# GRU state update rewritten as an interleaved scan, with output-weight quantisation moved ahead of the time loop

A Trainium2 kernel in raw Bass, reviewed for correctness before it was run.

## The reference

~~~python
import numpy as np
import jax
import jax.numpy as jnp
def _softmax(x, axis=-1):
    return jax.nn.softmax(x, axis=axis)
def _gelu(x):
    return jax.nn.gelu(x, approximate=True)
def _silu(x):
    return jax.nn.silu(x)
def _sigmoid(x):
    return jax.nn.sigmoid(x)
def _layernorm(x, axis=-1, eps=1e-05):
    m = jnp.mean(x, axis=axis, keepdims=True)
    v = jnp.var(x, axis=axis, keepdims=True)
    return (x - m) / jnp.sqrt(v + eps)
def _scatter_add(tgt, idx, src, axis=0):
    return tgt.at[idx].add(src)
def _segment_sum(src, seg, n):
    return jax.ops.segment_sum(src, seg, n)
kernel_name = 'mk_adaln_ffn_d1_seqx_r8_dcd929'
def setup_inputs(seed: int=0):
    np.random.seed(seed)
    _w = jnp.asarray
    def _rec_inputs():
        import jax
        import jax.numpy as jnp
        _rk = jax.random.key(seed)
        x = -1.394e-06 + 0.9999 * jax.random.normal(jax.random.fold_in(_rk, 1), (32, 32, 256), jnp.float32)
        _lenS = 32 - jax.random.randint(jax.random.fold_in(_rk, 7), (32,), 0, max(1, 32 // 4) + 1, jnp.int32)
        _lenS2 = 32 - jax.random.randint(jax.random.fold_in(_rk, 8), (32,), 0, max(1, 32 // 4) + 1, jnp.int32)
        cond_2048 = -0.00499425 + 1.0058 * jax.random.normal(jax.random.fold_in(_rk, 11), (32, 256), jnp.float32)
        return (x, cond_2048)
    x, cond_2048 = _rec_inputs()
    def _L0_cond_setup():
        import jax, jax.numpy as jnp
        import numpy as np
        B, T, D = (16, 128, 256)
        key = jax.random.key(seed)
        k0, k1, k2, k3 = jax.random.split(key, 4)
        scale = 1.0 / np.sqrt(D)
        return {'initial_state': jax.random.normal(k0, (B, D), jnp.float32), 'inputs': jax.random.normal(k1, (B, T, D), jnp.float32), 'W_ih': jax.random.normal(k2, (D, 3 * D), jnp.float32) * scale, 'W_hh': jax.random.normal(k3, (D, 3 * D), jnp.float32) * scale, 'b_ih': jnp.zeros((3 * D,), jnp.float32), 'b_hh': jnp.zeros((3 * D,), jnp.float32)}
    _L0_cond_all = _L0_cond_setup()
    _L0_cond_in = {k: v for k, v in _L0_cond_all.items() if k in ('W_ih', 'W_hh', 'b_ih', 'b_hh')}
    del _L0_cond_all
    def _L0_ffn_setup():
        import jax, jax.numpy as jnp
        import numpy as np
        B, S, D_IN, D_OUT = (4, 256, 256, 256)
        EPS = 1e-10
        key = jax.random.key(seed)
        kx, kw, kb = jax.random.split(key, 3)
        x = jax.random.normal(kx, (B, S, D_IN), dtype=jnp.float32)
        weight = jax.random.normal(kw, (D_OUT, D_IN), dtype=jnp.float32) * 0.02
        bias = jax.random.normal(kb, (D_OUT,), dtype=jnp.float32) * 0.02
        return {'x': x, 'weight': weight, 'bias': bias}
    _L0_ffn_all = _L0_ffn_setup()
    _L0_ffn_in = {k: v for k, v in _L0_ffn_all.items() if k in ('weight', 'bias')}
    del _L0_ffn_all
    return {'x': x, 'cond_2048': cond_2048, 'L0_cond_W_ih': _L0_cond_in['W_ih'], 'L0_cond_W_hh': _L0_cond_in['W_hh'], 'L0_cond_b_ih': _L0_cond_in['b_ih'], 'L0_cond_b_hh': _L0_cond_in['b_hh'], 'L0_ffn_weight': _L0_ffn_in['weight'], 'L0_ffn_bias': _L0_ffn_in['bias']}
def reference(x, cond_2048, L0_cond_W_ih, L0_cond_W_hh, L0_cond_b_ih, L0_cond_b_hh, L0_ffn_weight, L0_ffn_bias):
    import jax
    import jax.numpy as jnp
    def _L0_cond_ref(initial_state, inputs, W_ih, W_hh, b_ih, b_hh):
        import jax, jax.numpy as jnp
        import numpy as np
        B, T, D = (16, 128, 256)
        def cell(h, x):
            gi = x @ W_ih + b_ih
            gh = h @ W_hh + b_hh
            i_r, i_z, i_n = jnp.split(gi, 3, axis=-1)
            h_r, h_z, h_n = jnp.split(gh, 3, axis=-1)
            r = jax.nn.sigmoid(i_r + h_r)
            z = jax.nn.sigmoid(i_z + h_z)
            n = jnp.tanh(i_n + r * h_n)
            h_new = (1.0 - z) * n + z * h
            return (h_new, h_new)
        xs = jnp.swapaxes(inputs, 0, 1)
        _, hs = jax.lax.scan(cell, initial_state, xs)
        return jnp.swapaxes(hs, 0, 1)
    def _L0_ffn_ref(x, weight, bias):
        import jax, jax.numpy as jnp
        import numpy as np
        B, S, D_IN, D_OUT = (4, 256, 256, 256)
        EPS = 1e-10
        scale = jnp.mean(jnp.abs(weight))
        w_t = jnp.clip(jnp.round(weight / (scale + EPS)), -1.0, 1.0)
        w_ste = weight + jax.lax.stop_gradient(w_t * scale - weight)
        return jnp.einsum('bsi,oi->bso', x, w_ste) + bias
    x = x + _L0_ffn_ref(_L0_cond_ref(cond_2048, x, L0_cond_W_ih, L0_cond_W_hh, L0_cond_b_ih, L0_cond_b_hh), L0_ffn_weight, L0_ffn_bias)
    return x
_drawn_inputs = setup_inputs
def setup_inputs(seed=0):
    import zlib
    import numpy as np
    out = dict(_drawn_inputs(seed))
    spreads = {'L0_cond_b_ih': (0.0, 0.558), 'L0_cond_b_hh': (0.0, 0.8)}
    factors = {'L0_ffn_bias': 2.782}
    for name, (base, spread) in spreads.items():
        noise = np.random.default_rng([zlib.crc32(name.encode()), seed]).standard_normal(out[name].shape)
        drawn = base * np.exp(spread * noise) if base else spread * noise
        out[name] = jnp.asarray(drawn.astype(out[name].dtype))
    for name, factor in factors.items():
        out[name] = (out[name] * factor).astype(out[name].dtype)
    return out
~~~

## The kernel before

This version passed the check below.

~~~python
from contextlib import ExitStack
import concourse.bass as bass
from concourse import mybir
F32 = mybir.dt.float32
ALU = mybir.AluOpType
ACT = mybir.ActivationFunctionType
P = 128
B, T, D = 32, 32, 256
BLOCKS = P // B
BW = D // BLOCKS
HALVES = 2
HW = BW // HALVES
GATES = 3
GROUP = BLOCKS
GROUPS = T // GROUP
RING = 2 * GROUP
LOOPS = T // RING - 2
EPS = 1e-10
WARM_UP = 7
def gru_projection_kernel(nc, xT, x_rows, h0, w_ih, w_hh, gate_biases, w_out, b_out, y_rows):
    with ExitStack() as ctx:
        def sb(name, shape):
            return ctx.enter_context(nc.sbuf_tensor(name, shape, F32))
        def pb(name, width):
            return ctx.enter_context(nc.psum_tensor(name, [P, 512], F32))[:, 0:width]
        def sem(name):
            return ctx.enter_context(nc.semaphore(name))
        wi = sb("wi", [P, HALVES, BLOCKS, GATES * BW])
        wh = sb("wh", [P, HALVES, BLOCKS, GATES * BW])
        wt = sb("wt", [P, HALVES, D])
        w_pos = sb("w_pos", [P, HALVES, D])
        w_neg = sb("w_neg", [P, HALVES, D])
        w_abs = sb("w_abs", [P, HALVES, D])
        x_in = sb("x_in", [P, RING, HALVES, B])
        x_res = sb("x_res", [P, 2, D])
        y = sb("y", [P, 2, D])
        h_init = sb("h_init", [P, 2, BW])
        h = sb("h", [P, BW])
        hT = sb("hT", [P, HALVES, RING, B])
        biases = sb("biases", [P, 6, BW])
        gate_bias = sb("gate_bias", [P, GATES, BW])
        inputs = sb("inputs", [P, 2, 4, BW])
        out_bias = sb("out_bias", [P, D])
        zeros = sb("zeros", [P, D])
        ones = sb("ones", [P, P])
        r = sb("r", [P, BW])
        z = sb("z", [P, BW])
        u = sb("u", [P, BW])
        n = sb("n", [P, BW])
        rhn = sb("rhn", [P, BW])
        n_pre = sb("n_pre", [P, BW])
        zh = sb("zh", [P, BW])
        un = sb("un", [P, BW])
        abs_sum = sb("abs_sum", [P, 1])
        scale = sb("scale", [P, 1])
        above = sb("above", [P, 1])
        below = sb("below", [P, 1])
        table = sb("table", [P, 1])
        ps_rh = [pb(f"ps_rh{i}", 2 * BW) for i in range(2)]
        ps_z = [pb(f"ps_z{i}", BW) for i in range(2)]
        ps_in = pb("ps_in", GATES * BW)
        ps_y = [pb(f"ps_y{i}", D) for i in range(2)]
        ps_sum = pb("ps_sum", D)
        s_x = [sem(f"s_x{i}") for i in range(2)]
        s_res = [sem(f"s_res{i}") for i in range(2)]
        s_wi = sem("s_wi")
        s_wh = sem("s_wh")
        s_wo = sem("s_wo")
        s_h0 = sem("s_h0")
        s_bias = sem("s_bias")
        s_obias = sem("s_obias")
        s_stored = sem("s_stored")
        s_const = sem("s_const")
        s_flags = sem("s_flags")
        s_gbias = sem("s_gbias")
        s_gi = sem("s_gi")
        s_inputs = sem("s_inputs")
        s_seedz = sem("s_seedz")
        s_seedrh = sem("s_seedrh")
        s_yseed = sem("s_yseed")
        s_rh = sem("s_rh")
        s_zp = sem("s_zp")
        s_r = sem("s_r")
        s_u = sem("s_u")
        s_n = sem("s_n")
        s_rhn = sem("s_rhn")
        s_npre = sem("s_npre")
        s_un = sem("s_un")
        s_h = sem("s_h")
        s_hT = sem("s_hT")
        s_yp = sem("s_yp")
        s_y = sem("s_y")
        s_wt = sem("s_wt")
        s_abs = sem("s_abs")
        s_sum = sem("s_sum")
        block = ctx.enter_context(nc.Block())
        def known_below(t, bound):
            return isinstance(t, int) and t < bound
        @block.sync
        def _(sp):
            def load_x(g, slot):
                sp.dma_start(x_in[:, slot * GROUP:(slot + 1) * GROUP, :, :].rearrange("p t c b -> p (t c b)"),
                             xT[:, bass.ds(g * GROUP * BW, GROUP * BW)]).then_inc(s_x[slot], 16)
            def load_residual(g, slot):
                sp.dma_start(x_res[:, slot, :], x_rows[bass.ds(g * P, P), :]).then_inc(s_res[slot], 16)
            def store(g, slot):
                sp.dma_start(y_rows[bass.ds(g * P, P), :], y[:, slot, :]).then_inc(s_stored, 16)
            load_x(0, 0)
            for c in range(HALVES):
                sp.dma_start(wi[:, c].rearrange("p j n -> p (j n)"), w_ih[:, c, :]).then_inc(s_wi, 16)
            for c in range(HALVES):
                sp.dma_start(wh[:, c].rearrange("p j n -> p (j n)"), w_hh[:, c, :]).then_inc(s_wh, 16)
            load_x(1, 1)
            def period(g, slot, first=False, last=False):
                if not first:
                    sp.wait_ge(s_y, g - 1)
                    store(g - 2, slot)
                if not last:
                    sp.wait_ge(s_gi, (g + 1) * GROUP)
                    load_x(g + 2, slot)
                if not first:
                    sp.wait_ge(s_stored, 16 * (g - 1))
                load_residual(g, slot)
            for g in range(2):
                period(g, g, first=True)
            with sp.Fori(1, GROUPS // 2 - 1) as i:
                for slot in range(2):
                    period(2 * i + slot, slot)
            for g in range(GROUPS - 2, GROUPS):
                period(g, g % 2, last=True)
            for g in range(GROUPS - 2, GROUPS):
                sp.wait_ge(s_y, g + 1)
                store(g, g % 2)
            sp.wait_ge(s_stored, 16 * GROUPS)
        @block.gpsimd
        def _(pool):
            pool.dma_start(wt[:, :, :], w_out).then_inc(s_wo, 16)
            pool.dma_start(out_bias[:, :], b_out.to_broadcast([P, D])).then_inc(s_obias, 16)
        @block.scalar
        def _(act):
            act.dma_start(biases[:, :, :].rearrange("p g e -> p (g e)"),
                          gate_biases.to_broadcast([BLOCKS, B, 6 * BW])).then_inc(s_bias, 16)
            act.dma_start(h_init[:, :, :], h0).then_inc(s_h0, 16)
            act.wait_ge(s_const, 1)
            act.activation(table[:, :], zeros[:, 0:1], ACT.Sigmoid)
            def seed_z(s):
                act.activation(ps_z[s % 2], inputs[:, s % 2, 2, :], ACT.Copy).then_inc(s_seedz, 1)
            def seed_rh(s):
                act.activation(ps_rh[s % 2], inputs[:, s % 2, 0:2, :].rearrange("p g e -> p (g e)"),
                               ACT.Copy).then_inc(s_seedrh, 1)
            def seed_y(slot):
                act.activation(ps_y[slot], out_bias[:, :], ACT.Copy).then_inc(s_yseed, 1)
            def step(t, s):
                seeds = not (isinstance(t, int) and t == T - 1)
                if s % GROUP == 0 and not known_below(t, GROUP):
                    seed_y((s // GROUP + 1) % 2)
                if seeds:
                    act.wait_ge(s_inputs, t + 2)
                    if not known_below(t, 1):
                        act.wait_ge(s_u, t)
                    seed_z(s + 1)
                act.wait_ge(s_rh, t + 1)
                act.activation(r[:, :], ps_rh[s % 2][:, BW:2 * BW], ACT.Sigmoid).then_inc(s_r, 1)
                if seeds:
                    seed_rh(s + 1)
                act.wait_ge(s_zp, t + 1)
                act.activation(z[:, :], ps_z[s % 2], ACT.Sigmoid)
                act.activation(u[:, :], ps_z[s % 2], ACT.Sigmoid, scale=-1.0).then_inc(s_u, 1)
                for c in range(HALVES):
                    act.wait_ge(s_npre, HALVES * t + c + 1)
                    act.activation(n[:, c * HW:(c + 1) * HW], n_pre[:, c * HW:(c + 1) * HW],
                                   ACT.Tanh).then_inc(s_n, 1)
            act.wait_ge(s_flags, 1)
            act.wait_ge(s_inputs, 1)
            seed_z(0)
            seed_rh(0)
            for t in range(RING):
                step(t, t)
                if t == 0:
                    act.wait_ge(s_wo, 16)
                    act.activation(w_abs[:, :, :], wt[:, :, :], ACT.Abs, accum_out=abs_sum[:, :]).then_inc(s_abs, 1)
                    act.wait_ge(s_obias, 16)
            with act.Fori(1, LOOPS + 1) as i:
                for k in range(RING):
                    step(RING * i + k, k)
            for t in range(T - RING, T):
                step(t, t % RING)
            seed_y((GROUPS - 1) % 2)
        @block.tensor
        def _(pe):
            def tiles(bank, stationary, w, c0, c1, start=False, stop=True, seeded=True):
                for j in range(BLOCKS):
                    done = pe.matmul(bank[j * B:(j + 1) * B, :], stationary, w[:, j, c0:c1],
                                     start=start, stop=stop, tile_position=(0, j * B), skip_group_check=seeded)
                return done
            def input_product(t, s, rounds):
                if s % GROUP == 0:
                    pe.wait_ge(s_x[s // GROUP % 2], 16 * (rounds + 1))
                if not known_below(t, 1):
                    pe.wait_ge(s_inputs, t)
                for c in range(HALVES):
                    done = tiles(ps_in, x_in[:, s % RING, c, :], wi[:, c], 0, GATES * BW,
                                 start=c == 0, stop=c == 1, seeded=False)
                done.then_inc(s_gi, 1)
            def hidden_product(t, s):
                for c in range(HALVES):
                    pe.wait_ge(s_hT, HALVES * t + c + 1)
                    if c == 0:
                        pe.wait_ge(s_seedrh, t + 1)
                    done = tiles(ps_rh[s % 2], hT[:, c, s % RING, :], wh[:, c], 0, 2 * BW)
                done.then_inc(s_rh, 1)
                pe.wait_ge(s_seedz, t + 1)
                for c in range(HALVES):
                    done = tiles(ps_z[s % 2], hT[:, c, s % RING, :], wh[:, c], 2 * BW, 3 * BW)
                done.then_inc(s_zp, 1)
            def project(slot, c, half):
                cols = slice(half * D // 2, (half + 1) * D // 2)
                for q in range(GROUP):
                    done = pe.matmul(ps_y[slot][q * B:(q + 1) * B, cols], hT[:, c, (slot * GROUP + q + 1) % RING, :],
                                     wt[:, c, cols], start=False, stop=True, tile_position=(0, q * B),
                                     skip_group_check=True)
                return done
            def step(t, s, rounds):
                hidden_product(t, s)
                if not (isinstance(t, int) and t >= T - 2):
                    input_product(t + 2, (s + 2) % RING, rounds + (s + 2) // RING)
                if not known_below(t, GROUP):
                    piece = s % GROUP
                    if piece == 0:
                        pe.wait_ge(s_yseed, 2 * rounds + s // GROUP)
                        if isinstance(t, int) and t == GROUP:
                            pe.wait_ge(s_wt, 8)
                    done = project((s // GROUP + 1) % 2, piece % HALVES, piece // HALVES)
                    if piece == GROUP - 1:
                        done.then_inc(s_yp, 1)
            pe.wait_ge(s_const, 1)
            for _ in range(WARM_UP):
                pe.matmul(ps_sum, zeros[:, 0:P], zeros[:, :], start=True, stop=True)
            for bank in ps_rh + ps_z + ps_y:
                for j in range(BLOCKS):
                    done = pe.matmul(bank[j * B:(j + 1) * B, :], zeros[:, 0:B], zeros[:, 0:bank.shape[1]],
                                     start=True, stop=True, tile_position=(0, j * B))
            done.then_inc(s_flags, 1)
            pe.wait_ge(s_wi, 16 * HALVES)
            input_product(0, 0, 0)
            input_product(1, 1, 0)
            pe.wait_ge(s_wh, 16 * HALVES)
            for t in range(RING):
                step(t, t, 0)
                if t == 0:
                    pe.wait_ge(s_abs, 1)
                    pe.wait_ge(s_const, 2)
                    pe.matmul(ps_sum[:, 0:1], ones[:, :], abs_sum[:, :], start=True, stop=True).then_inc(s_sum, 1)
            with pe.Fori(1, LOOPS + 1) as i:
                for k in range(RING):
                    step(RING * i + k, k, i)
            for t in range(T - RING, T):
                step(t, t % RING, t // RING)
            pe.wait_ge(s_yseed, GROUPS)
            for c in range(HALVES):
                pe.wait_ge(s_hT, HALVES * T + c + 1)
                for half in range(2):
                    done = project((GROUPS - 1) % 2, c, half)
            done.then_inc(s_yp, 1)
        @block.vector
        def _(dve):
            halves = [slice(c * HW, (c + 1) * HW) for c in range(HALVES)]
            def take_inputs(t, s):
                dve.wait_ge(s_gi, t + 1)
                if not known_below(t, 2):
                    dve.wait_ge(s_seedrh, t - 1)
                dve.tensor_tensor(inputs[:, s % 2, 1:4, :].rearrange("p g e -> p (g e)"), ps_in,
                                  gate_bias[:, :, :].rearrange("p g e -> p (g e)"), ALU.add).then_inc(s_inputs, 1)
            def read_out(g, rounds, slot):
                dve.wait_ge(s_yp, g + 1)
                dve.wait_ge(s_res[slot], 16 * (rounds + 1))
                dve.tensor_tensor(y[:, slot, :], ps_y[slot], x_res[:, slot, :], ALU.add).then_inc(s_y, 1)
            def step(t, s, rounds):
                if not (isinstance(t, int) and t == T - 1):
                    take_inputs(t + 1, s + 1)
                if s % GROUP == 0 and not known_below(t, RING):
                    read_out(2 * rounds + s // GROUP - 2, rounds - 1, s // GROUP)
                dve.wait_ge(s_r, t + 1)
                for c, half in enumerate(halves):
                    dve.tensor_tensor(rhn[:, half], ps_rh[s % 2][:, half], r[:, half], ALU.mult).then_inc(s_rhn, 1)
                for c, half in enumerate(halves):
                    dve.wait_ge(s_rhn, HALVES * t + c + 1)
                    dve.tensor_tensor(n_pre[:, half], inputs[:, s % 2, 3, half], rhn[:, half], ALU.add).then_inc(s_npre, 1)
                dve.wait_ge(s_u, t + 1)
                old = h_init[:, 0, :] if known_below(t, 1) else h[:, :]
                dve.tensor_tensor(zh[:, :], z[:, :], old, ALU.mult)
                for c, half in enumerate(halves):
                    dve.wait_ge(s_n, HALVES * t + c + 1)
                    dve.tensor_tensor(un[:, half], u[:, half], n[:, half], ALU.mult).then_inc(s_un, 1)
                for c, half in enumerate(halves):
                    dve.wait_ge(s_un, HALVES * t + c + 1)
                    dve.tensor_tensor(h[:, half], un[:, half], zh[:, half], ALU.add).then_inc(s_h, 1)
                for c, half in enumerate(halves):
                    dve.wait_ge(s_h, HALVES * t + c + 1)
                    dve.transpose(hT[:, c, (s + 1) % RING, :], h[:, half]).then_inc(s_hT, 1)
            def prepare_w_out(t):
                if t == 1:
                    dve.wait_ge(s_sum, 1)
                    dve.tensor_scalar(scale[:, :], ps_sum[:, 0:1], 1.0 / (D * D), None, ALU.mult).then_inc(s_wt, 1)
                    dve.wait_ge(s_wt, 1)
                    dve.tensor_scalar(above[:, :], scale[:, :], EPS, 0.5, ALU.add, ALU.mult).then_inc(s_wt, 1)
                    dve.wait_ge(s_wt, 2)
                    dve.tensor_scalar(below[:, :], above[:, :], -1.0, None, ALU.mult).then_inc(s_wt, 1)
                    dve.tensor_scalar(w_pos[:, :, :], wt[:, :, :], above[:, :], scale[:, :], ALU.is_gt, ALU.mult).then_inc(s_wt, 1)
                if t == 2:
                    dve.wait_ge(s_wt, 3)
                    dve.tensor_scalar(w_neg[:, :, :], wt[:, :, :], below[:, :], scale[:, :], ALU.is_lt, ALU.mult).then_inc(s_wt, 1)
                    dve.wait_ge(s_wt, 5)
                    dve.tensor_tensor(w_pos[:, :, :], w_pos[:, :, :], w_neg[:, :, :], ALU.subtract).then_inc(s_wt, 1)
                if t == 3:
                    dve.wait_ge(s_wt, 6)
                    dve.tensor_tensor(w_neg[:, :, :], w_pos[:, :, :], wt[:, :, :], ALU.subtract).then_inc(s_wt, 1)
                    dve.wait_ge(s_wt, 7)
                    dve.tensor_tensor(wt[:, :, :], wt[:, :, :], w_neg[:, :, :], ALU.add).then_inc(s_wt, 1)
            dve.memset(zeros[:, :], 0.0).then_inc(s_const, 1)
            dve.memset(ones[:, :], 1.0).then_inc(s_const, 1)
            dve.wait_ge(s_bias, 16)
            dve.tensor_tensor(gate_bias[:, 0:2, :], biases[:, 0:2, :], biases[:, 3:5, :], ALU.add).then_inc(s_gbias, 1)
            dve.tensor_copy(gate_bias[:, 2, :], biases[:, 2, :]).then_inc(s_gbias, 1)
            for i in range(2):
                dve.tensor_copy(inputs[:, i, 0, :], biases[:, 5, :]).then_inc(s_gbias, 1)
            dve.wait_ge(s_h0, 16)
            for c in range(HALVES):
                dve.tensor_copy(hT[:, c, 0, :], h_init[:, 1, c * B:(c + 1) * B]).then_inc(s_hT, 1)
            dve.wait_ge(s_gbias, 4)
            take_inputs(0, 0)
            for t in range(RING):
                step(t, t, 0)
                prepare_w_out(t)
            with dve.Fori(1, LOOPS + 1) as i:
                for k in range(RING):
                    step(RING * i + k, k, i)
            for t in range(T - RING, T):
                step(t, t % RING, t // RING)
            for g in range(GROUPS - 2, GROUPS):
                read_out(g, g // 2, g % 2)
def _transposed(rows):
    rows = rows.reshape(BLOCKS, HALVES, HW, *rows.shape[1:])
    return rows.transpose(0, 2, 1, *range(3, rows.ndim)).reshape(P, HALVES, *rows.shape[3:])
def _by_block(w, order):
    w = w.reshape(*w.shape[:-1], GATES, BLOCKS, BW)[..., order, :, :]
    return w.swapaxes(-3, -2).reshape(*w.shape[:-3], GATES * D)
def kernel(x, cond_2048, L0_cond_W_ih, L0_cond_W_hh, L0_cond_b_ih, L0_cond_b_hh, L0_ffn_weight, L0_ffn_bias):
    import concourse.bacc as bacc
    import numpy as np
    from concourse.bass_utils import run_bass_kernel_spmd
    x, h0, w_ih, w_hh, b_ih, b_hh, w_out, b_out = (
        np.asarray(a) for a in (x, cond_2048, L0_cond_W_ih, L0_cond_W_hh, L0_cond_b_ih, L0_cond_b_hh,
                                L0_ffn_weight, L0_ffn_bias))
    r, z, n = range(GATES)
    packed_h0 = h0.reshape(B, BLOCKS, BW).swapaxes(0, 1).reshape(P, 1, BW)
    transposed_h0 = _transposed(h0.T).reshape(P, 1, BW)
    laid_out = {
        "xT": _transposed(x.transpose(2, 1, 0)).swapaxes(1, 2).reshape(P, T * BW),
        "x_rows": x.swapaxes(0, 1).reshape(T * B, D),
        "h0": np.concatenate([packed_h0, transposed_h0], axis=1),
        "w_ih": _by_block(_transposed(w_ih), [r, z, n]),
        "w_hh": _by_block(_transposed(w_hh), [n, r, z]),
        "gate_biases": np.concatenate([_by_block(b, [r, z, n]).reshape(BLOCKS, 1, GATES * BW) for b in (b_ih, b_hh)], axis=2),
        "w_out": _transposed(w_out.T),
        "b_out": b_out.reshape(1, D),
    }
    nc = bacc.Bacc("TRN2", target_bir_lowering=False, num_devices=1)
    arrays, args = {}, []
    for name, a in laid_out.items():
        arrays[name] = np.ascontiguousarray(a)
        args.append(nc.dram_tensor(name, a.shape, mybir.dt.from_np(a.dtype), kind="ExternalInput").ap())
    y_rows = nc.dram_tensor("y_rows", (T * B, D), F32, kind="ExternalOutput").ap()
    gru_projection_kernel(nc, *args, y_rows)
    got = run_bass_kernel_spmd(nc, [arrays], core_ids=[0]).results[0]["y_rows"]
    return np.ascontiguousarray(np.asarray(got).reshape(T, B, D).swapaxes(0, 1))
~~~

## The change

The change shortens the serial chain of each GRU step. The multiply and the add that formed the new state become one `tensor_tensor_scan` per half over interleaved pairs: a zero factor loads n, then u*n + z*h lands in the odd slot. The ternary quantisation of the output weights moves out of the first four steps into the start-up, with fewer passes through `scalar_tensor_tensor`. Tensor-engine warm-up now fills the wait for the input weights and uses the `ps_in` bank.

~~~diff
--- before.py
+++ after.py
@@ -15,9 +15,9 @@
 GROUPS = T // GROUP
 RING = 2 * GROUP
 LOOPS = T // RING - 2
 EPS = 1e-10
-WARM_UP = 7
+WARM_UP = 6, 0
 def gru_projection_kernel(nc, xT, x_rows, h0, w_ih, w_hh, gate_biases, w_out, b_out, y_rows):
     with ExitStack() as ctx:
         def sb(name, shape):
             return ctx.enter_context(nc.sbuf_tensor(name, shape, F32))
@@ -34,9 +34,11 @@
         x_in = sb("x_in", [P, RING, HALVES, B])
         x_res = sb("x_res", [P, 2, D])
         y = sb("y", [P, 2, D])
         h_init = sb("h_init", [P, 2, BW])
-        h = sb("h", [P, BW])
+        factors = sb("factors", [P, BW, 2])
+        addends = sb("addends", [P, BW, 2])
+        states = sb("states", [P, BW, 2])
         hT = sb("hT", [P, HALVES, RING, B])
         biases = sb("biases", [P, 6, BW])
         gate_bias = sb("gate_bias", [P, GATES, BW])
         inputs = sb("inputs", [P, 2, 4, BW])
@@ -44,24 +46,21 @@
         zeros = sb("zeros", [P, D])
         ones = sb("ones", [P, P])
         r = sb("r", [P, BW])
         z = sb("z", [P, BW])
-        u = sb("u", [P, BW])
-        n = sb("n", [P, BW])
         rhn = sb("rhn", [P, BW])
         n_pre = sb("n_pre", [P, BW])
-        zh = sb("zh", [P, BW])
-        un = sb("un", [P, BW])
         abs_sum = sb("abs_sum", [P, 1])
         scale = sb("scale", [P, 1])
         above = sb("above", [P, 1])
         below = sb("below", [P, 1])
+        minus_scale = sb("minus_scale", [P, 1])
         table = sb("table", [P, 1])
         ps_rh = [pb(f"ps_rh{i}", 2 * BW) for i in range(2)]
         ps_z = [pb(f"ps_z{i}", BW) for i in range(2)]
         ps_in = pb("ps_in", GATES * BW)
         ps_y = [pb(f"ps_y{i}", D) for i in range(2)]
-        ps_sum = pb("ps_sum", D)
+        ps_sum = pb("ps_sum", 1)
         s_x = [sem(f"s_x{i}") for i in range(2)]
         s_res = [sem(f"s_res{i}") for i in range(2)]
         s_wi = sem("s_wi")
         s_wh = sem("s_wh")
@@ -84,9 +83,9 @@
         s_u = sem("s_u")
         s_n = sem("s_n")
         s_rhn = sem("s_rhn")
         s_npre = sem("s_npre")
-        s_un = sem("s_un")
+        s_zh = sem("s_zh")
         s_h = sem("s_h")
         s_hT = sem("s_hT")
         s_yp = sem("s_yp")
         s_y = sem("s_y")
@@ -152,8 +151,10 @@
                 act.activation(ps_y[slot], out_bias[:, :], ACT.Copy).then_inc(s_yseed, 1)
             def step(t, s):
                 seeds = not (isinstance(t, int) and t == T - 1)
                 if s % GROUP == 0 and not known_below(t, GROUP):
+                    if known_below(t, RING):
+                        act.wait_ge(s_obias, 16)
                     seed_y((s // GROUP + 1) % 2)
                 if seeds:
                     act.wait_ge(s_inputs, t + 2)
                     if not known_below(t, 1):
@@ -164,23 +165,21 @@
                 if seeds:
                     seed_rh(s + 1)
                 act.wait_ge(s_zp, t + 1)
                 act.activation(z[:, :], ps_z[s % 2], ACT.Sigmoid)
-                act.activation(u[:, :], ps_z[s % 2], ACT.Sigmoid, scale=-1.0).then_inc(s_u, 1)
+                act.activation(factors[:, :, 1], ps_z[s % 2], ACT.Sigmoid, scale=-1.0).then_inc(s_u, 1)
                 for c in range(HALVES):
                     act.wait_ge(s_npre, HALVES * t + c + 1)
-                    act.activation(n[:, c * HW:(c + 1) * HW], n_pre[:, c * HW:(c + 1) * HW],
+                    act.activation(addends[:, c * HW:(c + 1) * HW, 0], n_pre[:, c * HW:(c + 1) * HW],
                                    ACT.Tanh).then_inc(s_n, 1)
+            act.wait_ge(s_wo, 16)
+            act.activation(w_abs[:, :, :], wt[:, :, :], ACT.Abs, accum_out=abs_sum[:, :]).then_inc(s_abs, 1)
             act.wait_ge(s_flags, 1)
             act.wait_ge(s_inputs, 1)
             seed_z(0)
             seed_rh(0)
             for t in range(RING):
                 step(t, t)
-                if t == 0:
-                    act.wait_ge(s_wo, 16)
-                    act.activation(w_abs[:, :, :], wt[:, :, :], ACT.Abs, accum_out=abs_sum[:, :]).then_inc(s_abs, 1)
-                    act.wait_ge(s_obias, 16)
             with act.Fori(1, LOOPS + 1) as i:
                 for k in range(RING):
                     step(RING * i + k, k)
             for t in range(T - RING, T):
@@ -233,25 +232,27 @@
                     done = project((s // GROUP + 1) % 2, piece % HALVES, piece // HALVES)
                     if piece == GROUP - 1:
                         done.then_inc(s_yp, 1)
             pe.wait_ge(s_const, 1)
-            for _ in range(WARM_UP):
-                pe.matmul(ps_sum, zeros[:, 0:P], zeros[:, :], start=True, stop=True)
             for bank in ps_rh + ps_z + ps_y:
                 for j in range(BLOCKS):
                     done = pe.matmul(bank[j * B:(j + 1) * B, :], zeros[:, 0:B], zeros[:, 0:bank.shape[1]],
                                      start=True, stop=True, tile_position=(0, j * B))
             done.then_inc(s_flags, 1)
+            def keep_warm(times):
+                for _ in range(times):
+                    pe.matmul(ps_in[:, 0:P], zeros[:, 0:P], zeros[:, 0:P], start=True, stop=True)
+            pe.wait_ge(s_const, 2)
+            pe.wait_ge(s_abs, 1)
+            pe.matmul(ps_sum, ones[:, :], abs_sum[:, :], start=True, stop=True).then_inc(s_sum, 1)
+            keep_warm(WARM_UP[0])
             pe.wait_ge(s_wi, 16 * HALVES)
             input_product(0, 0, 0)
+            keep_warm(WARM_UP[1])
             input_product(1, 1, 0)
             pe.wait_ge(s_wh, 16 * HALVES)
             for t in range(RING):
                 step(t, t, 0)
-                if t == 0:
-                    pe.wait_ge(s_abs, 1)
-                    pe.wait_ge(s_const, 2)
-                    pe.matmul(ps_sum[:, 0:1], ones[:, :], abs_sum[:, :], start=True, stop=True).then_inc(s_sum, 1)
             with pe.Fori(1, LOOPS + 1) as i:
                 for k in range(RING):
                     step(RING * i + k, k, i)
             for t in range(T - RING, T):
@@ -286,53 +287,51 @@
                 for c, half in enumerate(halves):
                     dve.wait_ge(s_rhn, HALVES * t + c + 1)
                     dve.tensor_tensor(n_pre[:, half], inputs[:, s % 2, 3, half], rhn[:, half], ALU.add).then_inc(s_npre, 1)
                 dve.wait_ge(s_u, t + 1)
-                old = h_init[:, 0, :] if known_below(t, 1) else h[:, :]
-                dve.tensor_tensor(zh[:, :], z[:, :], old, ALU.mult)
+                old = h_init[:, 0, :] if known_below(t, 1) else states[:, :, 1]
+                dve.tensor_tensor(addends[:, :, 1], z[:, :], old, ALU.mult).then_inc(s_zh, 1)
                 for c, half in enumerate(halves):
                     dve.wait_ge(s_n, HALVES * t + c + 1)
-                    dve.tensor_tensor(un[:, half], u[:, half], n[:, half], ALU.mult).then_inc(s_un, 1)
-                for c, half in enumerate(halves):
-                    dve.wait_ge(s_un, HALVES * t + c + 1)
-                    dve.tensor_tensor(h[:, half], un[:, half], zh[:, half], ALU.add).then_inc(s_h, 1)
+                    if c == 0:
+                        dve.wait_ge(s_zh, t + 1)
+                    pairs = [a[:, half, :].rearrange("p e k -> p (e k)") for a in (states, factors, addends)]
+                    dve.tensor_tensor_scan(*pairs, 0.0, ALU.mult, ALU.add).then_inc(s_h, 1)
                 for c, half in enumerate(halves):
                     dve.wait_ge(s_h, HALVES * t + c + 1)
-                    dve.transpose(hT[:, c, (s + 1) % RING, :], h[:, half]).then_inc(s_hT, 1)
-            def prepare_w_out(t):
-                if t == 1:
-                    dve.wait_ge(s_sum, 1)
-                    dve.tensor_scalar(scale[:, :], ps_sum[:, 0:1], 1.0 / (D * D), None, ALU.mult).then_inc(s_wt, 1)
-                    dve.wait_ge(s_wt, 1)
-                    dve.tensor_scalar(above[:, :], scale[:, :], EPS, 0.5, ALU.add, ALU.mult).then_inc(s_wt, 1)
-                    dve.wait_ge(s_wt, 2)
-                    dve.tensor_scalar(below[:, :], above[:, :], -1.0, None, ALU.mult).then_inc(s_wt, 1)
-                    dve.tensor_scalar(w_pos[:, :, :], wt[:, :, :], above[:, :], scale[:, :], ALU.is_gt, ALU.mult).then_inc(s_wt, 1)
-                if t == 2:
-                    dve.wait_ge(s_wt, 3)
-                    dve.tensor_scalar(w_neg[:, :, :], wt[:, :, :], below[:, :], scale[:, :], ALU.is_lt, ALU.mult).then_inc(s_wt, 1)
-                    dve.wait_ge(s_wt, 5)
-                    dve.tensor_tensor(w_pos[:, :, :], w_pos[:, :, :], w_neg[:, :, :], ALU.subtract).then_inc(s_wt, 1)
-                if t == 3:
-                    dve.wait_ge(s_wt, 6)
-                    dve.tensor_tensor(w_neg[:, :, :], w_pos[:, :, :], wt[:, :, :], ALU.subtract).then_inc(s_wt, 1)
-                    dve.wait_ge(s_wt, 7)
-                    dve.tensor_tensor(wt[:, :, :], wt[:, :, :], w_neg[:, :, :], ALU.add).then_inc(s_wt, 1)
+                    dve.transpose(hT[:, c, (s + 1) % RING, :], states[:, half, 1]).then_inc(s_hT, 1)
+            def prepare_w_out():
+                dve.wait_ge(s_sum, 1)
+                dve.tensor_scalar(scale[:, :], ps_sum[:, 0:1], 1.0 / (D * D), None, ALU.mult).then_inc(s_wt, 1)
+                dve.wait_ge(s_wt, 1)
+                dve.tensor_scalar(above[:, :], scale[:, :], EPS, 0.5, ALU.add, ALU.mult).then_inc(s_wt, 1)
+                dve.tensor_scalar(minus_scale[:, :], scale[:, :], -1.0, None, ALU.mult).then_inc(s_wt, 1)
+                dve.wait_ge(s_wt, 2)
+                dve.tensor_scalar(below[:, :], above[:, :], -1.0, None, ALU.mult).then_inc(s_wt, 1)
+                flat, pos, neg = (a[:, :, :].rearrange("p c o -> p (c o)") for a in (wt, w_pos, w_neg))
+                dve.tensor_scalar(pos, flat, above[:, :], None, ALU.is_gt).then_inc(s_wt, 1)
+                dve.wait_ge(s_wt, 5)
+                dve.scalar_tensor_tensor(neg, flat, below[:, :], pos, ALU.is_lt, ALU.subtract).then_inc(s_wt, 1)
+                dve.wait_ge(s_wt, 6)
+                dve.scalar_tensor_tensor(pos, neg, minus_scale[:, :], flat, ALU.mult, ALU.subtract).then_inc(s_wt, 1)
+                dve.wait_ge(s_wt, 7)
+                dve.tensor_tensor(flat, flat, pos, ALU.add).then_inc(s_wt, 1)
             dve.memset(zeros[:, :], 0.0).then_inc(s_const, 1)
             dve.memset(ones[:, :], 1.0).then_inc(s_const, 1)
+            dve.memset(factors[:, :, 0], 0.0).then_inc(s_const, 1)
             dve.wait_ge(s_bias, 16)
             dve.tensor_tensor(gate_bias[:, 0:2, :], biases[:, 0:2, :], biases[:, 3:5, :], ALU.add).then_inc(s_gbias, 1)
             dve.tensor_copy(gate_bias[:, 2, :], biases[:, 2, :]).then_inc(s_gbias, 1)
             for i in range(2):
                 dve.tensor_copy(inputs[:, i, 0, :], biases[:, 5, :]).then_inc(s_gbias, 1)
             dve.wait_ge(s_h0, 16)
             for c in range(HALVES):
                 dve.tensor_copy(hT[:, c, 0, :], h_init[:, 1, c * B:(c + 1) * B]).then_inc(s_hT, 1)
+            prepare_w_out()
             dve.wait_ge(s_gbias, 4)
             take_inputs(0, 0)
             for t in range(RING):
                 step(t, t, 0)
-                prepare_w_out(t)
             with dve.Fori(1, LOOPS + 1) as i:
                 for k in range(RING):
                     step(RING * i + k, k, i)
             for t in range(T - RING, T):
~~~

## The check

The check is the build for the chip, then a run in the instruction-level simulator with its race detector on. The run must end, and the outputs must be finite and agree with the reference within bounds. The ways it can end:

A. it passes
B. a data race: two accesses to the same memory (SBUF, PSUM or DRAM) that nothing orders, a PSUM bank conflict among them
C. a semaphore race: a wait that different increments can meet, or an increment or clear that is not ordered with a wait and can change what the wait sees
D. deadlock or hang: instructions wait on each other for ever, whether the build finds the cycle, the simulator stops, or the run times out
E. NaN or inf turns up in an output or on the way
F. wrong values: finite, but they differ from the reference by more than the check allows
G. a read of memory that was never written or still holds another tile's data, or an access out of bounds
H. the build refuses the kernel: no space, an operand or instruction that the hardware rules do not allow, or a check of the builder such as low-precision accumulation
I. the chip stops the program with an error

## The review, before the run

**Scan arithmetic.** `pairs` flattens `states`, `factors` and `addends` to 64 contiguous elements per half. At k=0 the factor is 0 and the addend is n, so the running value becomes n. At k=1 it becomes u*n + z*h. Both the 0.0 start and the carry from the previous pair are multiplied by zero, and every value is finite. `states[:, :, 1]` is the new h, and both readers (`old` and `transpose`) use that slot.

**Initialisation.** `dve.memset(factors[:, :, 0], 0.0)` raises `s_const` to 3, and nobody waits for 3. The scan follows on the same engine, after waits such as `dve.wait_ge(s_gbias, 4)` on later Vector instructions. The old code ordered `zh` in the same way, through later `s_un` increments, and passed. `old` does not read `states` at t=0, because `h_init` is used there.

**Order inside a step.**
- `addends[:, :, 1]` is written by Vector with `s_zh`. The scan waits for `t + 1`, with one increment per step.
- `addends[:, half, 0]` comes from ScalarE and is covered by `s_n` at 2t+c+1.
- `factors[:, :, 1]` is covered by `s_u`, waited before z*h.
- The transposes wait for `s_h` at 2t+c+1, with two scans per step.

**Reuse across steps.** ScalarE overwrites u at t+1 only after `s_zp` reaches t+2. TensorE raises that after `s_hT` reaches 2t+4. That needs the second transpose of step t, hence both scans. The tanh writes sit behind the same chain. Overwriting `states` follows the `s_zh` wait, so the read of `old` is complete.

**Least trusted place.** z*h writes the odd slots of `addends` while ScalarE may be writing tanh into the even slots. Nothing orders those two writes. They are disjoint 4-byte elements, so this is a race only if the detector compares bounding ranges rather than elements. Scan half 0 against tanh half 1 is disjoint even by range: elements 0–63 against 64–127.

**Quantisation.** `s_wt` counts scale 1, above 2, minus_scale 3, below 4, pos 5, neg 6, pos 7, flat 8.
- The waits 1, 2, 5, 6 and 7 cover each read, and TensorE still waits for 8 at t=4.
- neg = (w < below) − (w > above) = −w_t. Then (−w_t)(−scale) − w, plus w, matches the straight-through form of the reference.
- The ScalarE read of `wt` precedes its overwrite through `s_abs`, then `s_sum`.

**Start-up deadlock.** Vector now waits for `s_sum` before `take_inputs(0, 0)`. TensorE needs `s_const` 2, which is already issued, and `s_abs`. ScalarE needs `s_const` 1 and the DMA behind `s_wo`, and reaches the Abs before its waits on `s_flags` and `s_inputs`. There is no cycle. `input_product(1, 1, 0)` waits for `s_inputs` 1, which Vector raises after `s_gi` 1.

**PSUM.** There are eight full banks, as before. `keep_warm(WARM_UP[0])` writes `ps_in` before the first product, whose c=0 matmuls start a new group in every quadrant. `keep_warm(WARM_UP[1])` would overwrite an unread product, but it runs zero times. The PSUM page of the Trainium skill limits a clear by a starting matmul to its own bank and quadrants. The written-bits of `ps_rh`, `ps_z` and `ps_y`, set before `s_flags`, therefore survive. `ps_sum` has one write and one read, ordered by `s_sum`.

**Output bias.** `act.wait_ge(s_obias, 16)` now runs at t=4 only, just before the first `seed_y`. Later seeds follow in program order.

**Build rules.** All Vector operands start at partition 0, so the mixed-quadrant hang on the VectorE page cannot arise. Every dtype is fp32. The transpose now reads with step 2, which is new, but it is still a 32-column block per quadrant. No use of `h`, `u`, `n`, `un` or `s_un` remains.

Chances: A 84%, B 6%, C 1%, D 1%, E 1%, F 2%, G 1%, H 3%, I 1%.

Forecast: A

## The result

The version passed the check.

## Which parts matter

Each of these was run through the same check:

- the change without its part at lines 244 to 253 (from `pe.wait_ge(s_wi, 16 * HALVES)`) of the kernel before: deadlocked ("DeadlockException: Deadlock detected! / simulate(): machine quiescent with 54 timeline(s) still parked — deadlock: /   core 0 I-1494: parked on SemWait { wait: SyncWait { sync_type: semaphore, id: 133, ant_name: Some("s_sum"), wait_mode: sem_ge_imm, wait_value: Some(1), wait_reg: None }, receive_overhead_ns: 7 }")

## Why

**The new start-up order holds because the sum matmul comes first.** In code order, TensorE issues `pe.matmul(ps_sum, ones[:, :], abs_sum[:, :], start=True, stop=True).then_inc(s_sum, 1)` before either input product. Vector calls `prepare_w_out()`, which begins with `dve.wait_ge(s_sum, 1)`, before `take_inputs(0, 0)`. The matmul needs `s_const` 2, raised by Vector's second memset, and `s_abs` 1. ScalarE raises `s_abs` before its own waits on `s_flags` and `s_inputs`. No link in that chain needs `take_inputs`.

**The ablation shows what this rests on.** With the part from `pe.wait_ge(s_wi, 16 * HALVES)` taken out, the sum matmul goes back behind `step(0, 0, 0)`. The message shows a wait for `s_sum` at 1, and only Vector has such a wait. By the code, the holder is TensorE: it reaches `input_product(1, 1, 0)` first, where `pe.wait_ge(s_inputs, t)` asks for 1. Vector raises that only in `take_inputs(0, 0)`, after its `s_sum` wait. Each then waits for the other. The quoted text does not show TensorE's own wait; that comes from the code. Leaving ScalarE's Abs inside its loop should close a similar cycle through `act.wait_ge(s_inputs, 1)` (not run).

**The scan.** BW is 64 and HW is 32, so each half is 64 contiguous elements. The even factor is 0, which discards both the initial value and the previous pair's result. The even addend is n and the odd pair gives u*n + z*h. `s_n`, `s_zh` and `s_u` cover the operands that each step writes; the zero factors come from the start-up memset, which has no wait of its own but many Vector operations and waits behind it. Dropping `dve.wait_ge(s_zh, t + 1)` would leave the scan to read z*h on the same engine with no wait on its writer (not run).

**Interleaved writes.** Vector's z*h and ScalarE's first tanh may overlap in time in `addends`, one in odd elements and the other in even ones. Nothing orders them. The race detector was on and the check passed, which fits a comparison by element. The pass alone does not show whether the two overlapped in time in this run.

**Reuse in the next step.** ScalarE's next u waits for `s_zp` at t+2. That needs `s_hT` at 2t+4, both transposes of step t, and so both scans. `z`, `factors` and `addends` have been read by then.

**Quantisation counts.** The eight increments of `s_wt` are scale, above, minus_scale, below, pos, neg, pos and flat. TensorE still waits for 8. One operation fewer, with the waits unchanged, would stop Vector at one of its own `s_wt` waits, or TensorE at t = 4 if the missing one were the last (not run). Vector reads `wt` with no wait of its own on the load; `s_wo`, `s_abs` and `s_sum` carry the order. The same chain keeps the overwrite of `wt` behind ScalarE's read.

**The shared bank.** `keep_warm(WARM_UP[0])` writes `ps_in` before any product. The first product restarts each quadrant with `start=c == 0`. The second call has count 0. A positive count would overwrite a product that Vector may not yet have read, since no wait precedes it (not run).

**Output bias.** `act.wait_ge(s_obias, 16)` runs at t = 4, before the first `seed_y`. Without it the copy would not be ordered after the load (not run).

The single ablation settles the start-up order only. The other points rest on the code and the pass.

## On a chip

The VectorE page of the Trainium skill says that a same-engine read after write is unsafe without a semaphore, and that one intervening Vector operation or a semaphore removed the stale read; by the code, every scan operand has a semaphore wait or many operations in between. Nothing shown tests the zero-factor scan or the step-2 transpose on a chip, nor whether six warm-up matmuls have the timing effect they are there for.

## The review in hindsight

The review forecast A and was right. The deciding step was the start-up paragraph: "Vector now waits for `s_sum` before `take_inputs(0, 0)`", followed through `s_const` 2, `s_abs` and the Abs placed before ScalarE's waits, to "There is no cycle". The ablation confirms that order mattered here.

The review stated both halves of the dangerous pair: Vector's early `s_sum` wait, and `input_product(1, 1, 0)` waiting for `s_inputs` 1. It did not add that the sum matmul must therefore stand before that second product, nor that the old position would hang. Saying so would have marked the binding constraint.

It gave least trust to the interleaved writes in `addends` and made the doubt depend on how the detector compares accesses. That was a fair reservation, and no report came. The review also closed the zero-count `keep_warm(WARM_UP[1])` correctly by its count.

## What to carry to other kernels

When a wait moves earlier on one engine, find its increment on the other engine and list every wait that stands before it there. If one of those waits is met only by work behind the moved wait, the kernel deadlocks; the ablation here is that case. Move the consumer, the producer and the producer's own inputs together, then walk the start-up of all engines in code order.
